# Building the low-digit one-hots of merged tiles for four windows at a time in `merged_counts`, with the matching stationary operand in `unit`

A Trainium2 kernel in raw Bass, reviewed for correctness before it was run.

## The reference

~~~python
import numpy as np
import jax
import jax.numpy as jnp
def _softmax(x, axis=-1):
    return jax.nn.softmax(x, axis=axis)
def _gelu(x):
    return jax.nn.gelu(x, approximate=True)
def _silu(x):
    return jax.nn.silu(x)
def _sigmoid(x):
    return jax.nn.sigmoid(x)
def _layernorm(x, axis=-1, eps=1e-05):
    m = jnp.mean(x, axis=axis, keepdims=True)
    v = jnp.var(x, axis=axis, keepdims=True)
    return (x - m) / jnp.sqrt(v + eps)
def _scatter_add(tgt, idx, src, axis=0):
    return tgt.at[idx].add(src)
def _segment_sum(src, seg, n):
    return jax.ops.segment_sum(src, seg, n)
kernel_name = 'mk_gnn_resnorm_d2_gnn_r8_460da1'
def setup_inputs(seed: int=0):
    np.random.seed(seed)
    _w = jnp.asarray
    def _rec_inputs():
        import jax
        import jax.numpy as jnp
        _gk = jax.random.key(seed)
        x = -0.000202 + 1 * jax.random.normal(jax.random.fold_in(_gk, 1), (12500, 64), jnp.float32)
        src = jax.random.randint(jax.random.fold_in(_gk, 2), (400000,), 0, 12500, jnp.int32)
        dst = jnp.minimum((12500 * jax.random.uniform(jax.random.fold_in(_gk, 3), (400000,)) ** 2.0).astype(jnp.int32), 99999)
        _o = jnp.argsort(dst, stable=True)
        src = src[_o]
        dst = dst[_o]
        edge_attr_3 = jax.random.uniform(jax.random.fold_in(_gk, 12), (400000, 3), jnp.float32, 0.0, 1)
        return (x, src, dst, edge_attr_3)
    x, src, dst, edge_attr_3 = _rec_inputs()
    def _L0_gnn_setup():
        import jax, jax.numpy as jnp
        import numpy as np
        N_NODES = 12500
        N_EDGES = 125000
        IN_DIM = 64
        OUT_DIM = 64
        ATTR_DIM = 3
        K = 3
        EPS = 1e-14
        def _gmm_conv(x, src, dst, edge_attr, g, mu, sigma, root_w, bias):
            E = edge_attr.shape[0]
            diff = edge_attr[:, None, :] - mu[None, :, :]
            gauss = jnp.exp(jnp.sum(-0.5 * diff * diff / (EPS + sigma[None] ** 2), axis=-1))
            xj = x[src] @ g
            msg = jnp.einsum('eko,ek->eo', xj.reshape(E, K, OUT_DIM), gauss)
            summed = jax.ops.segment_sum(msg, dst, num_segments=N_NODES)
            cnt = jax.ops.segment_sum(jnp.ones((E,), x.dtype), dst, num_segments=N_NODES)
            aggr = summed / jnp.maximum(cnt, 1.0)[:, None]
            return aggr + x @ root_w + bias
        key = jax.random.key(seed)
        ks = jax.random.split(key, 8)
        x = jax.random.normal(ks[0], (N_NODES, IN_DIM), dtype=jnp.float32)
        edge_index = jax.random.randint(ks[1], (2, N_EDGES), 0, N_NODES, dtype=jnp.int64)
        edge_attr = jax.random.uniform(ks[2], (N_EDGES, ATTR_DIM), dtype=jnp.float32)
        g = jax.random.normal(ks[3], (IN_DIM, K * OUT_DIM), dtype=jnp.float32) / np.sqrt(IN_DIM)
        mu = jax.random.normal(ks[4], (K, ATTR_DIM), dtype=jnp.float32) * 0.5
        sigma = jnp.ones((K, ATTR_DIM), dtype=jnp.float32)
        root_w = jax.random.normal(ks[5], (IN_DIM, OUT_DIM), dtype=jnp.float32) / np.sqrt(IN_DIM)
        bias = jnp.zeros((OUT_DIM,), dtype=jnp.float32)
        return {'x': x, 'edge_index': edge_index, 'edge_attr': edge_attr, 'g': g, 'mu': mu, 'sigma': sigma, 'root_w': root_w, 'bias': bias}
    _L0_gnn_all = _L0_gnn_setup()
    _L0_gnn_in = {k: v for k, v in _L0_gnn_all.items() if k in ('g', 'mu', 'sigma', 'root_w', 'bias')}
    del _L0_gnn_all
    def _L1_gnn_setup():
        import jax, jax.numpy as jnp
        import numpy as np
        N_NODES = 12500
        N_EDGES = 200000
        IN_F, HID_F, OUT_F = (64, 64, 64)
        def _sage_conv(h, W_self, W_neigh, b, edge_src, edge_dst, n_nodes):
            msg = h[edge_src]
            nbr_sum = jax.ops.segment_sum(msg, edge_dst, num_segments=n_nodes)
            deg = jax.ops.segment_sum(jnp.ones((edge_dst.shape[0],), h.dtype), edge_dst, num_segments=n_nodes)
            nbr_mean = nbr_sum / jnp.maximum(deg, 1.0)[:, None]
            return h @ W_self + nbr_mean @ W_neigh + b
        key = jax.random.key(seed)
        ks = jax.random.split(key, 9)
        s = 1.0 / np.sqrt(IN_F)
        return {'feats': jax.random.normal(ks[0], (N_NODES, IN_F), jnp.float32), 'W_self1': jax.random.normal(ks[1], (IN_F, HID_F), jnp.float32) * s, 'W_neigh1': jax.random.normal(ks[2], (IN_F, HID_F), jnp.float32) * s, 'b1': jax.random.normal(ks[3], (HID_F,), jnp.float32) * s, 'W_self2': jax.random.normal(ks[4], (HID_F, OUT_F), jnp.float32) * s, 'W_neigh2': jax.random.normal(ks[5], (HID_F, OUT_F), jnp.float32) * s, 'b2': jax.random.normal(ks[6], (OUT_F,), jnp.float32) * s, 'edge_src': jax.random.randint(ks[7], (N_EDGES,), 0, N_NODES, jnp.int64), 'edge_dst': jax.random.randint(ks[8], (N_EDGES,), 0, N_NODES, jnp.int64)}
    _L1_gnn_all = _L1_gnn_setup()
    _L1_gnn_in = {k: v for k, v in _L1_gnn_all.items() if k in ('W_self1', 'W_neigh1', 'b1', 'W_self2', 'W_neigh2', 'b2')}
    del _L1_gnn_all
    return {'x': x, 'src': src, 'dst': dst, 'edge_attr_3': edge_attr_3, 'L0_gnn_g': _L0_gnn_in['g'], 'L0_gnn_mu': _L0_gnn_in['mu'], 'L0_gnn_sigma': _L0_gnn_in['sigma'], 'L0_gnn_root_w': _L0_gnn_in['root_w'], 'L0_gnn_bias': _L0_gnn_in['bias'], 'L1_gnn_W_self1': _L1_gnn_in['W_self1'], 'L1_gnn_W_neigh1': _L1_gnn_in['W_neigh1'], 'L1_gnn_b1': _L1_gnn_in['b1'], 'L1_gnn_W_self2': _L1_gnn_in['W_self2'], 'L1_gnn_W_neigh2': _L1_gnn_in['W_neigh2'], 'L1_gnn_b2': _L1_gnn_in['b2']}
def reference(x, src, dst, edge_attr_3, L0_gnn_g, L0_gnn_mu, L0_gnn_sigma, L0_gnn_root_w, L0_gnn_bias, L1_gnn_W_self1, L1_gnn_W_neigh1, L1_gnn_b1, L1_gnn_W_self2, L1_gnn_W_neigh2, L1_gnn_b2):
    import jax
    import jax.numpy as jnp
    def _L0_gnn_ref(x, edge_index, edge_attr, g, mu, sigma, root_w, bias):
        import jax, jax.numpy as jnp
        import numpy as np
        N_NODES = 12500
        N_EDGES = 125000
        IN_DIM = 64
        OUT_DIM = 64
        ATTR_DIM = 3
        K = 3
        EPS = 1e-14
        def _gmm_conv(x, src, dst, edge_attr, g, mu, sigma, root_w, bias):
            E = edge_attr.shape[0]
            diff = edge_attr[:, None, :] - mu[None, :, :]
            gauss = jnp.exp(jnp.sum(-0.5 * diff * diff / (EPS + sigma[None] ** 2), axis=-1))
            xj = x[src] @ g
            msg = jnp.einsum('eko,ek->eo', xj.reshape(E, K, OUT_DIM), gauss)
            summed = jax.ops.segment_sum(msg, dst, num_segments=N_NODES)
            cnt = jax.ops.segment_sum(jnp.ones((E,), x.dtype), dst, num_segments=N_NODES)
            aggr = summed / jnp.maximum(cnt, 1.0)[:, None]
            return aggr + x @ root_w + bias
        src, dst = (edge_index[0], edge_index[1])
        h = x
        out = _gmm_conv(x, src, dst, edge_attr, g, mu, sigma, root_w, bias)
        return jax.nn.silu(out + h)
    def _L1_gnn_ref(feats, W_self1, W_neigh1, b1, W_self2, W_neigh2, b2, edge_src, edge_dst):
        import jax, jax.numpy as jnp
        import numpy as np
        N_NODES = 12500
        N_EDGES = 200000
        IN_F, HID_F, OUT_F = (64, 64, 64)
        def _sage_conv(h, W_self, W_neigh, b, edge_src, edge_dst, n_nodes):
            msg = h[edge_src]
            nbr_sum = jax.ops.segment_sum(msg, edge_dst, num_segments=n_nodes)
            deg = jax.ops.segment_sum(jnp.ones((edge_dst.shape[0],), h.dtype), edge_dst, num_segments=n_nodes)
            nbr_mean = nbr_sum / jnp.maximum(deg, 1.0)[:, None]
            return h @ W_self + nbr_mean @ W_neigh + b
        n = feats.shape[0]
        h = _sage_conv(feats, W_self1, W_neigh1, b1, edge_src, edge_dst, n)
        h = jax.nn.relu(h)
        return _sage_conv(h, W_self2, W_neigh2, b2, edge_src, edge_dst, n)
    edge_index = jnp.stack([src, dst])
    x = _layernorm(x + _L0_gnn_ref(x, edge_index, edge_attr_3, L0_gnn_g, L0_gnn_mu, L0_gnn_sigma, L0_gnn_root_w, L0_gnn_bias), axis=-1)
    x = _layernorm(x + _L1_gnn_ref(x, L1_gnn_W_self1, L1_gnn_W_neigh1, L1_gnn_b1, L1_gnn_W_self2, L1_gnn_W_neigh2, L1_gnn_b2, src, dst), axis=-1)
    return x
_drawn_inputs = setup_inputs
def setup_inputs(seed=0):
    import zlib
    import numpy as np
    out = dict(_drawn_inputs(seed))
    spreads = {'L0_gnn_sigma': (1.0, 0.2), 'L0_gnn_bias': (0.0, 0.1)}
    factors = {}
    for name, (base, spread) in spreads.items():
        noise = np.random.default_rng([zlib.crc32(name.encode()), seed]).standard_normal(out[name].shape)
        drawn = base * np.exp(spread * noise) if base else spread * noise
        out[name] = jnp.asarray(drawn.astype(out[name].dtype))
    for name, factor in factors.items():
        out[name] = (out[name] * factor).astype(out[name].dtype)
    return out
~~~

## The kernel before

This version passed the check below.

Parts that the change does not touch are left out, as marked.

~~~python
from contextlib import ExitStack
import concourse.bass as bass
from concourse import mybir
F32 = mybir.dt.float32
I32 = mybir.dt.int32
F16 = mybir.dt.float16
BF16 = mybir.dt.bfloat16
ALU = mybir.AluOpType
ACT = mybir.ActivationFunctionType
AX_X = mybir.AxisListType.X
P = 128
D = 64
K = 3
A = 3
LN_EPS = 1e-5
SIGMA_EPS = 1e-14
NT = 98
KB = 32
W = 4
JW = P // W
NU = JW // 2
RU = 4
U = 4
CB = KB // U
HB = NT // 2
HP = NT + 1
GW = NT * W
CW = HP * W
NW = NT * JW
AW = K * D + 1
TW = 3 * D
PK = 4096
DT = 2
T4 = 16
TM = 48
NI = (T4 - DT - 1) // 2
QC = DT + 1 + 6 * NI + 3
QM = QC + TM - T4
ORDER = list(range(DT + 1)) \
# ... lines 40 to 43 left out
LP = AT2 + 8
RE = 13896
ROWS = (1, 2, 1, 0)
RB = sum(ROWS)
T_WIN, T_B0, T_CHUNK, T_TILES, T_XT = 0, 11, 12, 12 + U, 12 + U + U // 2
PO = 256
T_X = T_XT + 1
TW_ = T_X + 2 * JW + 2
LW = JW // 2
BIG = float(1 << 23)
PIECES = 14
PARTS = ((0, 26), (26, 24), (50, 24), (74, 24))
def gnn_kernel(nc, x, src, dst, attr, g, mu, sigma, root_w, bias, w_self1, w_neigh1, b1,
               w_self2, w_neigh2, b2, out):
    N = x.shape[0]
    E = src.shape[0]
    NB = NT * KB
    GE = KB * P
    FULL = E // GE
    REST = E - FULL * GE
    LAST = N - (NT - 1) * P
    EVEN = FULL // 16 * 16
    PAD = NT * P - 1
    assert FULL == NT - 1 and 0 < REST < GE and REST % P == 0 and 0 < LAST < P and PAD >= N
    count = [nc.dram_tensor(f"count{k}", [3, n, P, NT, P], BF16).ap() for k, (_, n) in enumerate(PARTS)]
    idx_d = nc.dram_tensor("idx_d", [P, NB], I32).ap()
    cols_d = nc.dram_tensor("cols_d", [4, P, NB], F32).ap()
    tab_d = nc.dram_tensor("tab_d", [NT, TW_], I32).ap()
    win_d = nc.dram_tensor("win_d", [NT, JW], I32).ap()
    with ExitStack() as ctx:
        def sb(name, shape, dt=F32):
            return ctx.enter_context(nc.sbuf_tensor(name, shape, dt))
        def sem(name):
            return ctx.enter_context(nc.semaphore(name))
        rA = sb("rA", [P, NT * AW])
        rB = sb("rB", [P, 2 * HP * P // 2])
        gcol = sb("gcol", [P, NB + 2])
        locol = sb("locol", [P, NB + 2], BF16)
        rE = sb("rE", [P, RE])
        acc = rA[:].rearrange("p (t a) -> p t a", a=AW)
        stage = rB[:].bitcast(BF16).rearrange("p (s h n) -> p s h n", s=2, n=P)
        gath = rE[:, 0:2 * KB * D].rearrange("p (s b d) -> p s b d", s=2, d=D)
        o = 2 * KB * D
        wgath = rE[:, o:o + 2 * CB * AW].rearrange("p (s b a) -> p s b a", s=2, a=AW)
        o += 2 * CB * AW
        onehot = rE[:, o:o + 2 * CB * P].rearrange("p (s b n) -> p s b n", s=2, n=P)
        o += 2 * CB * P
        comp = rE[:, o:o + RU * 4 * CW // 2].bitcast(F16).rearrange("p (r b c) -> p r b c", r=2 * RU, b=2)
        o_lo = o + RU * 4 * CW // 2
        lo1h = rE[:, o_lo:o_lo + RU * 4 * P // 2].bitcast(F16).rearrange("p (r c b) -> p r c b", r=2 * RU, b=2)
        lo_flat = rE[:, o_lo:o_lo + RU * 4 * P // 2].bitcast(F16).rearrange("p (r w c) -> p r w c", r=2 * RU, w=2)
        assert o_lo + RU * 4 * P // 2 <= RE
        o_src = 2 * KB * D
        o_dst = o
        attr_nat = rA[0:NT, 0:A * GE].rearrange("p (e a) -> p e a", a=A)
        sq_nat = rA[0:NT, A * GE:(A + 1) * GE]
        wst = rA[:, 0:K * NB].rearrange("p (k b) -> p k b", k=K)
        w_nat = rB[0:NT, 0:K * GE].rearrange("p (k e) -> p k e", k=K)
        o = (A + 1) * GE
        same = rA[:, o:o + NB // 2].bitcast(BF16)[:, 0:E // P - 1]
        ones_t = rA[:, o + NB // 2:o + NB // 2 + NT]
        same_p = rA[:, o + NB // 2 + NT:o + NB // 2 + NT + 2]
        src_st = rE[:, 0:NB].bitcast(I32)
        src_nat = rE[0:NT, o_src:o_src + GE]
        hi_st = rE[:, o_src:o_src + NB].bitcast(I32)
        dst_nat = rE[0:NT, o_dst:o_dst + GE]
        hit_t = rE[0:NT, o_dst:o_dst + KB * NT].rearrange("p (k t) -> p k t", t=NT)
        hit_j = rE[0:NT, o_dst + KB * NT:o_dst + KB * NT + KB * JW].rearrange("p (k j) -> p k j", j=JW)
        sel = rE[0:NT, o_dst:o_dst + JW * JW].rearrange("p (e j) -> p e j", j=JW)
        sel2 = rE[0:NT, o_dst + JW * JW:o_dst + 2 * JW * JW].rearrange("p (e j) -> p e j", j=JW)
        o = o_dst + KB * (NT + JW)
        tabf, rank = rE[:, o:o + TW_], rE[:, o + TW_:o + TW_ + JW]
        o += TW_ + JW
        hist = rE[:, o:o + 2 * JW].rearrange("p (c j) -> p c j", c=2)
        tb = rE[:, o + 2 * JW:o + 8 * JW].rearrange("p (k j) -> p k j", j=JW)
        o += 8 * JW
        wj = rE[:, o:o + 2 * KB].bitcast(I32).rearrange("p (c k) -> p c k", c=2)
        wg = rE[:, o + 2 * KB:o + 4 * KB].rearrange("p (c k) -> p c k", c=2)
        near, rel, place = [rE[:, o + k * JW:o + (k + 1) * JW] for k in range(3)]
        assert o + 4 * KB <= RE
        dst_col = gcol[:, 0:NB]
        T1 = rB[:, 0:NT * TW // 2].bitcast(BF16).rearrange("p (t c d) -> p t c d", c=3, d=D)
        T2 = rE[:, 0:NT * TW // 2].bitcast(BF16).rearrange("p (t c d) -> p t c d", c=3, d=D)
        ring = rA[:, 0:2 * NT * P // 2].bitcast(BF16).rearrange("p (s h n) -> p s h n", s=2, n=P)
        x_all = rE[:, 600:600 + NT * D].rearrange("p (t d) -> p t d", d=D)
        o = 600 + NT * D
        cat0 = rE[:, o:o + 2048].rearrange("p (s t c) -> p s t c", s=2, t=4)
        catT0 = rE[:, o + 2048:o + 4096].rearrange("p (s h t c) -> p s h t c", s=2, h=2, t=4)
        z0 = rE[:, o + 4096:o + 4608].rearrange("p (s t d) -> p s t d", s=2, d=D)
        y0 = rE[:, o + 4608:o + 5120].rearrange("p (s t d) -> p s t d", s=2, d=D)
        assert o + 5120 <= RE
        f0 = rE[:, 0:GW // 2].bitcast(BF16)
        r1 = rE[:, 200:200 + GW]
        cat = gcol[:, 0:2 * P].rearrange("p (s c) -> p s c", s=2)
        catT = gcol[:, 256:256 + 2 * P].rearrange("p (s c) -> p s c", s=2)
        tot = gcol[:, 512:512 + 2 * D].rearrange("p (s d) -> p s d", s=2)
        zt = gcol[:, 640:640 + D]
        ht = gcol[:, 704:704 + D]
        rt = gcol[:, 768:768 + D]
        xt = gcol[:, 832:832 + D]
        ot = gcol[:, 896:896 + 2 * D].rearrange("p (s d) -> p s d", s=2)
        bst = gcol[:, 1024:1030]
        bag = gcol[:, 1032:1034]
        sd = gcol[:, 1036:1037]
        rs = gcol[:, 1038:1039]
        cols = sb("cols", [P, 2, 4, KB])
        idx = sb("idx", [P, 2, KB], I32)
        tab = sb("tab", [1, 2 * TW_], I32)
        ftab = sb("ftab", [1, JW], I32)
        tabw = sb("tabw", [P, TW_], I32)
        winw = sb("winw", [P, JW], I32)
        tri = sb("tri", [P, NT])
        cfg = sb("cfg", [1, 8], I32)
        musig = sb("musig", [P, 2, K * A])
        consts = sb("consts", [P, 4, K * A])
        iota = sb("iota", [P, P])
        iota_2 = sb("iota_2", [P, P, 2], F16)
        iota_h = sb("iota_h", [P, P], F16)
        iperm = sb("iperm", [P, GW], F16)
        pidx = sb("pidx", [P, 1])
        ident = sb("ident", [P, P])
        tile128 = sb("tile128", [P, NT])
        tile_g = sb("tile_g", [P, NT])
        win_g = sb("win_g", [P, JW])
        wbase = sb("wbase", [P, JW])
        hand = sb("hand", [P, 3])
        gr = sb("gr", [P, LP])
        gm = sb("gm", [P, LP])
        lr = sb("lr", [P, 2 * LP], BF16)
        fbase = sb("fbase", [P, 1])
        zero = sb("zero", [P, 2 * P], BF16)
        local = sb("local", [P, CB])
        bound = sb("bound", [P, NT])
        rcnt = tri
        bias_t = sb("bias_t", [P, 3, D])
        w0 = sb("w0", [P, 2, D])
        w1 = sb("w1", [P, D])
        w2 = sb("w2", [P, D])
        stat = sb("stat", [P, 4, NT])
        eps_t = sb("eps_t", [P, 1])
        bmx = sb("bmx", [P, KB])
        bmn = sb("bmn", [P, KB])
# ... lines 186 to 193 left out
        ci = sb("ci", [P, 2, U], I32)
        both, behind2, merged_i, parts_i, parts = sca, bmx, winw, wi, wf
        win_p = bmn
        pw = [ctx.enter_context(nc.psum_tensor(f"pw{i}", [P, 2, 512], F32)) for i in range(4)]
        pb = [pw[i // 2][:, i % 2, :] for i in range(8)]
        pu = [pw[0], pw[1], pw[3]]
        sums = pb[4:6]
        extra = pb[6]
# ... lines 202 to 277 left out
        FIELDS = 5
        nats = [src_nat, dst_nat] + [w_nat[:, k, :] for k in range(K)]
        stages = [src_st, dst_col] + [wst[:, k, :] for k in range(K)]
        QUADS = KB // 4
        def evacuate(eng, n, done):
# ... lines 283 to 285 left out
            i = pb[n % 4][:, 0:4 * NT].rearrange("p (k g) -> p k g", k=4)
            (eng.copy if eng is nc.scalar else eng.tensor_copy)(o, i).then_inc(done, 1)
        def on_act(n):
            return n < 2 * QUADS or n % 2 == 1
# ... lines 290 to 293 left out
        FIX = {n: f for f, n in enumerate(sorted({n for _, n in PARTS}))}
        assert len(FIX) == 2
        MU_DONE, ID_DONE, H_DONE = 1, 4, 7
        NORM = ((11, 0, 28), (18, 28, 56), (25, 56, 84), (27, 84, NT))
# ... lines 298 to 302 left out
        def _(sp):
# ... lines 304 to 395 left out
            def load_counts(part, t, s):
                with sp.Fori(0, planes, 1) as pl:
                    for h in range(2):
                        sp.wait_ge(d_fr[s][h], sp.snap(free[s], min_val=1, max_val=6 * NT))
                        sp.dma_start(ring[:, s, None, None, h * HB:(h + 1) * HB, :],
                                     count[part].rearrange("l t p h n -> p l t h n")[:, bass.ds(pl, 1), bass.ds(t, 1), h * HB:(h + 1) * HB, :]
# ... lines 402 to 411 left out
        def _(pool):
            pool.iota(iota[:], [[1, P]], base=0, channel_multiplier=0, allow_small_or_imprecise_dtypes=True).then_inc(s_const, 1)
            pool.wait_ge(s_const, 1)
            pool.iota(pidx[:], [[1, 1]], base=0, channel_multiplier=1, allow_small_or_imprecise_dtypes=True).then_inc(s_const, 1)
            pool.wait_ge(s_const, 2)
            pool.iota(iperm[:], [[1, NT], [NT, W]], base=0, channel_multiplier=0, allow_small_or_imprecise_dtypes=True).then_inc(s_const, 1)
            pool.wait_ge(s_const, 3)
            pool.iota(tile128[:], [[P, NT]], base=0, channel_multiplier=0, allow_small_or_imprecise_dtypes=True).then_inc(s_const, 1)
            pool.wait_ge(s_const, 4)
            pool.iota(tile_g[:], [[-GW * JW, NT]], base=0, channel_multiplier=0, allow_small_or_imprecise_dtypes=True).then_inc(s_const, 1)
            pool.wait_ge(s_const, 5)
            pool.iota(win_g[:], [[-GW, JW]], base=0, channel_multiplier=0, allow_small_or_imprecise_dtypes=True).then_inc(s_const, 1)
            pool.wait_ge(s_v, H_DONE)
            pool.wait_ge(s_src, 16)
# ... lines 426 to 444 left out
        def _(act):
# ... lines 446 to 493 left out
            def windows(i, s, last=False, merged=None, m=None):
                act.wait_ge(a_st[s], 16 * i + 1)
                act.sem_inc(s_tick[2], 1)
                for u in range(U):
# ... lines 498 to 508 left out
                    for jj in range(4):
                        j = 4 * u + jj
                        act.wait_ge(a_used, 2 * NU * i + (s * NU + j + RU + 1))
                        act.copy(stage[:, s, :, j * 2 * W:(j + 1) * 2 * W].rearrange("p h (w n) -> p w h n", w=2),
                                 pu[j % 3][:, :, 0:CW].rearrange("p w (h n) -> p w h n", n=W)).then_inc(a_evac, 1)
                        if ahead:
                            rows(s2, u2, jj)
# ... lines 516 to 615 left out
        def _(pe):
# ... lines 617 to 645 left out
            pe.wait_ge(s_pre_t, 1)
            pe.matmul(pb[5][0:NT, 0:2], tri[0:NT, :], top[0:NT, :], start=True, stop=True).then_inc(s_tile, 1)
            pe.wait_ge(s_same, 1)
            pe.matmul(pb[4][0:NT, 256:257], ones_t, same_p[:, 0:1], start=True, stop=True).then_inc(s_same, 1)
            for f in range(2, FIELDS):
                field(f)
# ... lines 652 to 657 left out
            for k in range(2):
                pe.matmul(sums[k][:, 0:AW], zero[:, 0:P], zero[:, 0:AW], start=True, stop=True).then_inc(a_comb[k], 1)
            oh = [pe.alloc_register(f"oh{k}") for k in range(2)]
            xr = pe.alloc_register("xr")
# ... lines 662 to 673 left out
            def pairs(bank, many, slot, before):
# ... lines 675 to 677 left out
                with pe.Fori(0, many, 1):
# ... lines 679 to 681 left out
                    for b in range(2):
                        ins = pe.matmul(bank[:, 0:CW], lo1h[:, bass.ds(r, 1), :, b].rearrange("p o c -> p (o c)"),
                                        comp[:, bass.ds(r, 1), b, :].rearrange("p o c -> p (o c)"), start=False, stop=False,
                                        skip_group_check=True)
                    ins.then_inc(x_used, 1)
                    pe.reg_add(xr, xr, 1)
            def rest(many):
                pe.wait_ge(x_add, pe.snap(xk, min_val=1, max_val=1 << 24))
                pairs(extra, many, lambda q: q % RU + RU, None)
                pe.reg_add(xk, xk, 1)
            def chunk(t, s, u):
# ... lines 693 to 697 left out
                pe.wait_ge(a_wg, U * t + (2 * U + u + 1))
                pe.sem_inc(s_tick[0], 1)
                pe.wait_ge(a_wgd, U * t + (2 * U + u + 1))
                pe.sem_inc(s_tick[0], 1)
                side = u % 2
                with pe.Fori(0, many, 1):
                    k = pe.snap(oh[side], min_val=1, max_val=1 << 24)
                    pe.wait_ge(a_oh[side], k + 1)
                    for bb in range(CB):
                        ins = pe.matmul(sums[side][:, 0:AW], onehot[:, side, bb, :], wgath[:, side, bb, :],
                                        start=(bb == 0), stop=(bb == CB - 1))
                    ins.then_inc(a_comb[side], 1)
                    pe.reg_add(oh[side], oh[side], 1)
            def evacuated(t, n):
                if n == 0:
                    pe.wait_ge(a_evac, t * NU + 2)
                elif n >= 3:
                    pe.wait_ge(a_evac, t * NU + n)
            def unit(t, n, pairs_w):
                evacuated(t, n)
                pe.wait_ge(a_pair, t * NU + (n + 1))
                for w in range(2):
                    if pairs_w == 0:
                        r = 2 * n % (2 * RU)
                        ins = pe.matmul(pu[n % 3][:, w, 0:CW], lo_flat[:, r, w, :], comp[:, r, w, :], start=True, stop=True)
                        if n % (NU // U) == 2 and w == 0:
                            ins.then_inc(a_chunk, 1)
                    for p in range(pairs_w):
                        r = ((2 * n + w) * pairs_w + p) % (2 * RU)
                        for b in range(2):
                            ins = pe.matmul(pu[n % 3][:, w, 0:CW], lo1h[:, r, :, b], comp[:, r, b, :],
                                            start=(p == b == 0), stop=(p == pairs_w - 1 and b == 1))
                            if n % (NU // U) == 2 and w == p == b == 0:
                                ins.then_inc(a_chunk, 1)
                ins.then_inc(a_used, 1)
            def next_of(t):
                return pe.snap((t + 1) % 2, min_val=0, max_val=1)
            def first_tile(t):
                s = pe.snap(t % 2, min_val=0, max_val=1)
                pe.wait_ge(a_col, 32 * t + 33)
                pe.sem_inc(s_tick[0], 1)
                for u in range(U):
                    if u % 2 == 0:
                        pe.load(many_w, tab[0:1, bass.ds(s * TW_ + (T_X + u // 2 * LW), LW)])
                    for n in range(u * NU // U, (u + 1) * NU // U):
                        evacuated(t, n)
                        pe.sem_inc(s_tick[0], 1)
                        for w in range(2):
                            pairs(pu[n % 3][:, w, :], part_of(many_w[(2 * n + w) % LW], 1, PK, NB // 2), lambda q: q % (2 * RU),
                                  a_chunk if n % (NU // U) == 2 and w == 0 else None)
                        pe.matmul(pu[n % 3][:, 1, 0:1], zero[:, 0:P], zero[:, 0:1], start=False, stop=False,
                                  skip_group_check=True).then_inc(a_used, 1)
                        if n % (NU // U) == 1:
                            chunk(t, s, u)
                pe.sem_inc(a_list, 1)
            def listed(s):
# ... lines 754 to 757 left out
                pe.sem_inc(a_list, 1)
            def tile_counts(t, pairs_w, late=True, s=None):
                other = next_of(t) if s is None else 1 - s
                s = pe.snap(t % 2, min_val=0, max_val=1) if s is None else s
                for u in range(U):
                    for n in range(u * NU // U, (u + 1) * NU // U):
# ... lines 764 to 766 left out
                        unit(t, n, pairs_w)
                        if late and n == 2 // max(1, pairs_w) - 1:
                            listed(other)
                        if n % (NU // U) == 1:
# ... lines 771 to 788 left out
            pe.wait_ge(s_bound, 1)
            pe.matmul(pb[5][0:1, 0:P], bound[:, 0:1], ident[:], start=True, stop=True).then_inc(s_bound, 1)
            pe.wait_ge(s_cfg, 5)
            planes = pe.value_load(cfg[0:1, 2:3], min_val=1, max_val=3)
# ... lines 793 to 839 left out
            for n in range(2):
# ... lines 841 to 864 left out
                def apply(t, s):
                    pe.wait_ge(m["ca"], t + 3)
                    pe.wait_ge(m["post"], t + 1)
                    pe.matmul(pb[4 + s][:, 0:D], catT[:, s, :], weights[:], start=True, stop=True).then_inc(m["mm"], 1)
                dense(0, 0)
                dense(1, 1)
# ... lines 871 to 880 left out
        def _(dve):
# ... lines 882 to 886 left out
            V = nc.vector
# ... lines 888 to 969 left out
            for c in range(2):
# ... lines 971 to 974 left out
                V.tensor_tensor(hit_j, iota[0:NT, None, 0:JW].broadcast_to([NT, KB, JW]),
                                wg[0:NT, c, :, None].broadcast_to([NT, KB, JW]), ALU.is_equal).then_inc(s_hit, 1)
            def gauss(j):
                k, a = divmod(j, A)
# ... lines 979 to 988 left out
            link(V.scalar_tensor_tensor(same, behind_d, float(TM * P), same, ALU.is_ge, ALU.mult))
            V.tensor_reduce(same_p[:, 0:1], same, AX_X, ALU.max).then_inc(s_same, 1)
            dve.wait_ge(s_hist, 2)
            for c in range(2):
# ... lines 993 to 1026 left out
            link(V.tensor_scalar(code, pairs, 1.5, None, ALU.is_gt))
            link(V.tensor_scalar(code, code, top[0:NT, 0:1], None, ALU.max))
            link(V.tensor_scalar(code, code, top[0:NT, 1:2], None, ALU.mult))
            link(V.tensor_scalar(code, code, 0.5, None, ALU.is_lt))
# ... lines 1031 to 1042 left out
            link(V.tensor_scalar(code, code, float(JW), None, ALU.mult))
            link(V.tensor_tensor(code, code, iota[0:NT, 0:JW], ALU.add))
            V.tensor_copy(winw[0:NT], hist[0:NT, 0, :])
            before = running(sca[0:NT, 0:1], scb[0:NT, 0:1])[:, 0, :]
            V.tensor_scalar(top[0:NT, 0:1], before[:, JW - 1:JW], 1.0, None, ALU.is_lt)
            V.tensor_scalar(tabf[0:NT, T_XT:T_X], before[:, JW - 1:JW], 1.0, None, ALU.max)
            link(V.tensor_tensor(at, before, flag, ALU.mult))
            slots = tabf[0:NT, T_X:TW_ - 2].rearrange("p (e f) -> p e f", f=2)
            link(V.tensor_tensor(sel, at[:, None, :].broadcast_to([NT, JW, JW]),
                                 rank[0:NT, :, None].broadcast_to([NT, JW, JW]), ALU.is_equal))
            for f, what in enumerate((code, rest)):
                link(V.tensor_tensor(sel2, sel, what[:, None, :].broadcast_to([NT, JW, JW]), ALU.mult))
                link(V.tensor_reduce(slots[:, :, f], sel2, AX_X, ALU.add))
            V.scalar_tensor_tensor(slots[:, 0, 0:1], top[0:NT, 0:1], float(JW), slots[:, 0, 0:1], ALU.mult, ALU.add)
            link(V.scalar_tensor_tensor(slots[:, 0, 1:2], top[0:NT, 0:1], float(NB), slots[:, 0, 1:2], ALU.mult, ALU.add))
            link(V.tensor_copy(tabw[0:NT], tabf[0:NT]))
            V.tensor_copy(tabw[0:DT, T_X:T_X + JW], winw[0:DT]).then_inc(s_tabw, 1)
            for j in range(2, K * A):
                gauss(j)
            dve.wait_ge(s_out0, 16)
            link(V.scalar_tensor_tensor(gcol[:, 0:NB], dst_col, float(NT), hi_st, ALU.mult, ALU.add))
            for n in range(2 * QUADS, FIELDS * QUADS):
                if not on_act(n):
                    evacuate(dve, n, s_evv)
            dve.wait_ge(s_tabw, 1)
            V.tensor_copy(iota_h[:], iota[:])
            V.tensor_scalar(win_p[:], iota[:, 0:JW], float(GW * P), None, ALU.mult)
            V.memset(comp[:].rearrange("p r b c -> p (r b) c")[:, :, GW:CW], 1.0)
            V.memset(gr[:], -1.0e6)
            V.memset(gm[:], -1.0e6)
            V.memset(lr[:], -1.0)
            V.memset(wgath[:, :, :, K * D:AW], 1.0).then_inc(a_ones, 1)
            V.memset(bound[:], 0.0)
            dve.wait_ge(s_outw, 16 * K)
            dve.wait_ge(s_eva, done_act(FIELDS * QUADS - 1))
            dve.wait_ge(s_evv, done_dve(FIELDS * QUADS - 1))
            link(V.memset(rA[:], 0.0))
            dve.sem_inc(a_add, 1)
            for k in range(2):
                dve.sem_inc(a_oh[k], 1)
            ck = dve.alloc_register("ck")
            cs = [dve.alloc_register(f"cs{k}") for k in range(2)]
            prev = [dve.alloc_register(f"prev{k}") for k in range(2)]
            xr = dve.alloc_register("xr")
            xk = dve.alloc_register("xk")
            many_w = [dve.alloc_register(f"many{k}") for k in range(LW)]
            xw = [dve.alloc_register(f"xw{k}") for k in range(2)]
            xn = dve.alloc_register("xn")
            dve.reg_mov(ck, 1)
            for k in range(2):
# ... lines 1093 to 1102 left out
            def ones_of(r, b, base):
                one = isinstance(r, int)
                V.tensor_tensor(lo1h[:, r] if one else lo1h[:, bass.ds(r, 1)].rearrange("p o c b -> p (o c) b"), iota_2[:],
                                locol[:, bass.ds(b, 2)][:, None, :].broadcast_to([P, P, 2]), ALU.is_equal)
                for h in range(2):
                    out_c = comp[:, r, h, 0:GW] if one else comp[:, bass.ds(r, 1), h, 0:GW].rearrange("p o c -> p (o c)")
                    if isinstance(base, float):
                        ins = V.tensor_scalar(out_c, iperm[:], base, gcol[:, bass.ds(b + h, 1)], ALU.add, ALU.is_equal)
                    else:
                        ins = V.tensor_scalar(out_c, iperm[:], gcol[:, bass.ds(b + h, 1)], base, ALU.subtract, ALU.is_equal)
                return ins
            def ones_at(r, j, at, even):
# ... lines 1115 to 1118 left out
                return ins
            def pairs_of(b0, many, base, free, slot):
                with dve.Fori(0, many, 1) as c:
                    q = dve.snap(xr, min_val=1, max_val=1 << 24)
                    r = slot(q)
                    dve.wait_ge(x_used, q + free)
                    b = nc.s_assert_within(b0 + c * 2, 0, NB, skip_runtime_bounds_check_because="b0 + 2 many <= NB + 1")
                    ones_of(r, b, base).then_inc(x_rdy, 1)
# ... lines 1127 to 1129 left out
            def rest_used():
                dve.wait_ge(x_used, dve.snap(xr, min_val=1, max_val=1 << 24) + (2 * RU - 1))
            words = [dve.alloc_register(f"word{k}") for k in range(T_X + 2)]
            def part_of(word, c, size, low, top):
# ... lines 1134 to 1141 left out
            def prepare(t, s, u):
# ... lines 1143 to 1155 left out
                with dve.Fori(0, many, 1) as c:
# ... lines 1157 to 1164 left out
                    dve.wait_ge(a_loc, k)
                    V.tensor_tensor(onehot[:, side], iota[:, None, :].broadcast_to([P, CB, P]),
                                    local[:, :, None].broadcast_to([P, CB, P]),
                                    ALU.is_equal).then_inc(a_oh[side], 1)
                    dve.reg_mov(prev[side], tile)
                    dve.reg_add(cs[side], cs[side], 1)
                    dve.reg_add(ck, ck, 1)
            def tile_base(t):
                return tile_g[:, t:t + 1] if isinstance(t, int) else tile_g[:, bass.ds(t, 1)]
            def at_hand(q, t, pairs_w):
                dve.wait_ge(a_pair, q * NU)
# ... lines 1176 to 1186 left out
                dve.sem_inc(s_tick[3], 1)
                dve.load(many_w[0:1], tab[0:1, bass.ds(s * TW_ + T_B0, 1)])
                b0 = nc.s_assert_within(dve.snap(many_w[0], min_val=0, max_val=NB - AT1), 0, NB - AT1,
                                        skip_runtime_bounds_check_because="the tables hold batches up to NB - AT1")
                V.tensor_scalar(gm[:, 0:AT1], gcol[:, bass.ds(b0, AT1)], tile_base(t), float(P), ALU.add, ALU.mult).then_inc(a_mrg, 1)
                merge_step(m, 1)
                V.tensor_tensor(gm[:, 0:AT1], gm[:, 0:AT1], locol[:, bass.ds(b0, AT1)], ALU.add).then_inc(a_mrg, 1)
            def merge(m):
                merge_step(m, 3)
                V.tensor_tensor(both[:], both[:], win_p[:, None, :].broadcast_to([P, 2, JW]), ALU.subtract).then_inc(a_mrg, 1)
                merge_step(m, 4)
                V.tensor_scalar(behind2[:], both[:, 0, :], 0.0, BIG, ALU.is_lt, ALU.mult).then_inc(a_mrg, 1)
                merge_step(m, 5)
                V.tensor_tensor(both[:, 0, :], both[:, 0, :], behind2[:], ALU.add).then_inc(a_mrg, 1)
                merge_step(m, 6)
                V.tensor_tensor(merged_i[:], both[:, 0, :], both[:, 1, :], ALU.min).then_inc(a_mrg, 1)
                merge_step(m, 7)
                V.tensor_scalar(parts_i[:, 0, :], merged_i[:], 7, None, ALU.logical_shift_right)
                V.tensor_scalar(parts_i[:, 1, :], merged_i[:], P - 1, None, ALU.bitwise_and).then_inc(a_mrg, 1)
                merge_step(m, 8)
            def merged_counts(q, t, s=None, behind=2, following=None):
                other = slot_of(q + 1) if s is None else 1 - s
                s = slot_of(q) if s is None else s
                dve.wait_ge(a_pair, q * NU)
                V.tensor_copy(parts[:], parts_i[:]).then_inc(a_hand, 1)
                words_of(q, s)
                dve.wait_ge(a_hand, q + (1 - DT))
                for u in range(U):
                    for n in range(u * NU // U, (u + 1) * NU // U):
                        free = n + 1 if behind < 2 else max(n + 1, min(n + 3, 4))
                        dve.wait_ge(a_used, q * NU + free)
                        r = 2 * n % (2 * RU)
                        for w in range(2):
                            j = 2 * n + w
                            V.tensor_scalar(lo_flat[:, r, w, :], iota_h[:], parts[:, 1, j:j + 1], None, ALU.is_equal)
                            ins = V.tensor_scalar(comp[:, r, w, 0:GW], iperm[:], parts[:, 0, j:j + 1], None, ALU.is_equal)
                        ins.then_inc(a_pair, 1)
                        if n == 1:
                            listed(q - 1, other)
                            base_of(q, t)
                        if n % (NU // U) == 1:
                            prepare(q, s, u)
                        if following is not None:
                            merge_between(n, q, following, other)
                for k in range(2):
                    dve.reg_mov(xw[k], words[T_X + k])
                dve.reg_mov(xn, words[T_XT])
            def merge_between(n, q, following, other):
                t, m = following
                if n == 6:
                    merge_ahead(q + 1, t, m, other)
                if n == NU - 2:
                    merge(m)
            def base_of(q, t):
                V.tensor_scalar(wbase[:], win_g[:], tile_base(t), None, ALU.add).then_inc(a_base, 1)
                dve.wait_ge(a_base, q + 1)
                dve.sem_inc(s_tick[3], 1)
            def bound_of(t, s):
                V.tensor_reduce(bound[:, t:t + 1] if isinstance(t, int) else bound[:, bass.ds(t, 1)],
                                stage[:, bass.ds(s, 1), NT, :].rearrange("p o n -> p (o n)"), AX_X, ALU.max).then_inc(a_bnd, 1)
            def first_tile(t):
                s = slot_of(t)
                words_of(t, s)
                base_of(t, t)
                for u in range(U):
                    if u % 2 == 0:
                        dve.load(many_w, tab[0:1, bass.ds(s * TW_ + (T_X + u // 2 * LW), LW)])
                    for n in range(u * NU // U, (u + 1) * NU // U):
                        for w in range(2):
                            word = many_w[(2 * n + w) % LW]
                            pairs_of(part_of(word, 0, PK, 0, NB - 2), part_of(word, 1, PK, 1, NB // 2),
                                     float(GW * (2 * n + w)) if t == 0 else wbase[:, 2 * n + w:2 * n + w + 1], 0, lambda q: q % (2 * RU))
                        if n % (NU // U) == 1:
                            prepare(t, s, u)
# ... lines 1261 to 1263 left out
            def listed(t, s):
                with dve.Fori(0, dve.snap(xn, min_val=1, max_val=JW), 1) as e:
                    v = dve.snap(xw[0], min_val=JW, max_val=(1 << 24) - 1)
                    j = dve.snap(v % JW, min_val=0, max_val=JW - 1)
                    b0, many = dve.snap(xw[1], min_val=0, max_val=NB), dve.snap(v // JW, min_val=1, max_val=NB // 2)
                    dve.wait_ge(a_used, t * NU + (NU + RU))
                    dve.sem_inc(s_tick[3], 1)
                    rest_of(b0, many, wbase[:, bass.ds(j, 1)])
# ... lines 1272 to 1274 left out
                    counts = stage[:, bass.ds(s, 1), :, bass.ds(j * W, W)].rearrange("p o h n -> p (o h) n")
                    V.tensor_tensor(counts, extra[:, 0:CW].rearrange("p (h n) -> p h n", n=W), counts, ALU.add).then_inc(x_add, 1)
                    dve.reg_add(xk, xk, 1)
                dve.wait_ge(x_add, dve.snap(xk, min_val=1, max_val=1 << 24))
                bound_of(t, s)
            def tile_counts(q, t, pairs_w, late=True, s=None, following=None):
                other = slot_of(q + 1) if s is None else 1 - s
                s = slot_of(q) if s is None else s
# ... lines 1283 to 1286 left out
                for u in range(U):
                    for n in range(u * NU // U, (u + 1) * NU // U):
                        dve.wait_ge(a_used, q * NU + (n + 1 + RU - RU // pairs_w))
                        for w in range(2):
                            j = 2 * n + w
# ... lines 1292 to 1309 left out
            for t in range(DT):
                first_tile(t)
            dve.wait_ge(x_used, dve.snap(xr, min_val=1, max_val=1 << 24) + (2 * RU - 1))
            dve.sem_inc(a_pair, DT * NU)
            tile_counts(DT, DT, 2, late=False, s=0, following=(TM, 0))
# ... lines 1315 to 1405 left out
            GR = [(c, c % 2, min(4, NT - 4 * c)) for c in range(25)]
            def scale(c, s, n):
                if c >= 2:
                    dve.wait_ge(e_tr, c - 1)
                V.tensor_tensor(cat0[:, s, 0:n, 0:K * D], acc[:, 4 * c:4 * c + n, 0:K * D],
                                rcnt[:, 4 * c:4 * c + n, None].broadcast_to([P, n, K * D]), ALU.mult).then_inc(e_cat, 1)
            def biased(c, s, n):
                dve.wait_ge(e_mm, c + 1)
                V.tensor_tensor(z0[:, s, 0:n, :], pb[6 + s][:, 0:n * D].rearrange("p (t d) -> p t d", d=D),
                                bias_t[:, 0:1, :].broadcast_to([P, n, D]), ALU.add).then_inc(e_z, 1)
            def residual(c, s, n):
                dve.wait_ge(e_y, c + 1)
# ... lines 1418 to 1448 left out
            PARTS_N = 7
# ... lines 1450 to 1466 left out
            for n in range(2):
# ... lines 1468 to 1486 left out
                def hidden(t, s, i):
                    dve.wait_ge(m["mm"], t + 3)
                    V.tensor_tensor(zt, pb[4 + s][:, 0:D], bias_t[:, 1, :], ALU.add).then_inc(d_st, 1)
                    dve.wait_ge(d_st, t * 4 + 1)
                    V.tensor_scalar(piece_of(T2, t, 0), zt, 0.0, None, ALU.max).then_inc(d_st, 1)
                    dve.wait_ge(d_st, t * 4 + 2)
                    dve.wait_ge(m["post"], t + 2)
                    V.scalar_tensor_tensor(rt, zt, 0.0, piece_of(T2, t, 0), ALU.max, ALU.subtract).then_inc(d_st, 1)
                    dve.wait_ge(d_st, t * 4 + 3)
                    V.tensor_copy(piece_of(T2, t, 1), rt).then_inc(d_st, 1)
# ... lines 1497 to 1528 left out
_INS = ["x", "src", "dst", "edge_attr_3", "L0_gnn_g", "L0_gnn_mu", "L0_gnn_sigma", "L0_gnn_root_w", "L0_gnn_bias",
        "L1_gnn_W_self1", "L1_gnn_W_neigh1", "L1_gnn_b1", "L1_gnn_W_self2", "L1_gnn_W_neigh2", "L1_gnn_b2"]
def kernel(**inputs):
# ... lines 1532 to 1536 left out
    for name in _INS:
        a = np.ascontiguousarray(inputs[name])
        arrays[f"in_{name}"] = a
        args.append(nc.dram_tensor(f"in_{name}", a.shape, mybir.dt.from_np(a.dtype), kind="ExternalInput").ap())
    shape = arrays["in_x"].shape
    args.append(nc.dram_tensor("out", shape, F32, kind="ExternalOutput").ap())
# ... lines 1543 to 1546 left out
~~~

## The change

For tiles counted in merged form, the Vector engine built one 128-wide one-hot of the low digit per window with a `tensor_scalar`, two per unit. The change builds four windows in one fp16 `tensor_tensor`, comparing a replicated iota `iota_4` with a four-column slice of an fp16 key `lo_key`. TensorE then takes its stationary operand as every fourth element of the block. The waits on `a_used` are raised because two consecutive units now share one block.

~~~diff
--- before.py
+++ after.py
@@ -90,9 +90,9 @@
         o += 2 * CB * P
         comp = rE[:, o:o + RU * 4 * CW // 2].bitcast(F16).rearrange("p (r b c) -> p r b c", r=2 * RU, b=2)
         o_lo = o + RU * 4 * CW // 2
         lo1h = rE[:, o_lo:o_lo + RU * 4 * P // 2].bitcast(F16).rearrange("p (r c b) -> p r c b", r=2 * RU, b=2)
-        lo_flat = rE[:, o_lo:o_lo + RU * 4 * P // 2].bitcast(F16).rearrange("p (r w c) -> p r w c", r=2 * RU, w=2)
+        lo_four = rE[:, o_lo:o_lo + RU * 4 * P // 2].bitcast(F16).rearrange("p (h r c w) -> p h r c w", h=2, r=2, w=4)
         assert o_lo + RU * 4 * P // 2 <= RE
         o_src = 2 * KB * D
         o_dst = o
         attr_nat = rA[0:NT, 0:A * GE].rearrange("p (e a) -> p e a", a=A)
@@ -157,9 +157,10 @@
         musig = sb("musig", [P, 2, K * A])
         consts = sb("consts", [P, 4, K * A])
         iota = sb("iota", [P, P])
         iota_2 = sb("iota_2", [P, P, 2], F16)
-        iota_h = sb("iota_h", [P, P], F16)
+        iota_4 = sb("iota_4", [P, P, 4], F16)
+        lo_key = sb("lo_key", [P, JW], F16)
         iperm = sb("iperm", [P, GW], F16)
         pidx = sb("pidx", [P, 1])
         ident = sb("ident", [P, P])
         tile128 = sb("tile128", [P, NT])
@@ -718,9 +719,9 @@
                 pe.wait_ge(a_pair, t * NU + (n + 1))
                 for w in range(2):
                     if pairs_w == 0:
                         r = 2 * n % (2 * RU)
-                        ins = pe.matmul(pu[n % 3][:, w, 0:CW], lo_flat[:, r, w, :], comp[:, r, w, :], start=True, stop=True)
+                        ins = pe.matmul(pu[n % 3][:, w, 0:CW], lo_four[:, r // 4, 0, :, n % 2 * 2 + w], comp[:, r, w, :], start=True, stop=True)
                         if n % (NU // U) == 2 and w == 0:
                             ins.then_inc(a_chunk, 1)
                     for p in range(pairs_w):
                         r = ((2 * n + w) * pairs_w + p) % (2 * RU)
@@ -1064,9 +1065,9 @@
             for n in range(2 * QUADS, FIELDS * QUADS):
                 if not on_act(n):
                     evacuate(dve, n, s_evv)
             dve.wait_ge(s_tabw, 1)
-            V.tensor_copy(iota_h[:], iota[:])
+            V.tensor_copy(iota_4[:], iota[:, :, None].broadcast_to([P, P, 4]))
             V.tensor_scalar(win_p[:], iota[:, 0:JW], float(GW * P), None, ALU.mult)
             V.memset(comp[:].rearrange("p r b c -> p (r b) c")[:, :, GW:CW], 1.0)
             V.memset(gr[:], -1.0e6)
             V.memset(gm[:], -1.0e6)
@@ -1207,19 +1208,22 @@
             def merged_counts(q, t, s=None, behind=2, following=None):
                 other = slot_of(q + 1) if s is None else 1 - s
                 s = slot_of(q) if s is None else s
                 dve.wait_ge(a_pair, q * NU)
+                V.tensor_copy(lo_key[:], parts_i[:, 1, :])
                 V.tensor_copy(parts[:], parts_i[:]).then_inc(a_hand, 1)
                 words_of(q, s)
                 dve.wait_ge(a_hand, q + (1 - DT))
                 for u in range(U):
                     for n in range(u * NU // U, (u + 1) * NU // U):
-                        free = n + 1 if behind < 2 else max(n + 1, min(n + 3, 4))
+                        free = n + 2 - n % 2 if behind < 2 else max(n + 2 - n % 2, min(n + 3, 4))
                         dve.wait_ge(a_used, q * NU + free)
                         r = 2 * n % (2 * RU)
+                        if n % 2 == 0:
+                            V.tensor_tensor(lo_four[:, r // 4, 0], iota_4[:],
+                                            lo_key[:, None, 2 * n:2 * n + 4].broadcast_to([P, P, 4]), ALU.is_equal)
                         for w in range(2):
                             j = 2 * n + w
-                            V.tensor_scalar(lo_flat[:, r, w, :], iota_h[:], parts[:, 1, j:j + 1], None, ALU.is_equal)
                             ins = V.tensor_scalar(comp[:, r, w, 0:GW], iperm[:], parts[:, 0, j:j + 1], None, ALU.is_equal)
                         ins.then_inc(a_pair, 1)
                         if n == 1:
                             listed(q - 1, other)
~~~

## The check

The check is the build for the chip, then a run in the instruction-level simulator with its race detector on. The run must end, and the outputs must be finite and agree with the reference within bounds. The ways it can end:

A. it passes
B. a data race: two accesses to the same memory (SBUF, PSUM or DRAM) that nothing orders, a PSUM bank conflict among them
C. a semaphore race: a wait that different increments can meet, or an increment or clear that is not ordered with a wait and can change what the wait sees
D. deadlock or hang: instructions wait on each other for ever, whether the build finds the cycle, the simulator stops, or the run times out
E. NaN or inf turns up in an output or on the way
F. wrong values: finite, but they differ from the reference by more than the check allows
G. a read of memory that was never written or still holds another tile's data, or an access out of bounds
H. the build refuses the kernel: no space, an operand or instruction that the hardware rules do not allow, or a check of the builder such as low-precision accumulation
I. the chip stops the program with an error

## The review, before the run

**Layout.** The region holds 2048 fp16 elements per partition, and `lo_four` splits them as 2·2·128·4. `lo_four[:, h, 0]` starts at element 1024·h and is 512 long, so it covers `lo1h` slots 0–1 or 4–5. With `r = 2 * n % 8`, units n = 0, 1 use h = 0 and units 2, 3 use h = 1. The column `n % 2 * 2 + w` of the block built from `lo_key[..., 2 * n:2 * n + 4]` is window 2n+w for both units of a pair. The last slice is 28:32, inside JW = 32.

**Write before read.** The block is written at even n, ahead of the `comp` writes whose last one increments `a_pair`. Unit n waits `a_pair >= t * NU + (n + 1)`, and unit n+1 waits for more. The removed `lo_flat` writes relied on the same in-order completion.

**Block reuse inside a merged tile.** The consumer `act.wait_ge(a_used, ... + j + RU + 1)` shows that `a_used` reaches q·16+k+5 once unit k of tile q is done. At even n the block was last read by units n-4 and n-3, so q·16+n+2 is needed, and `n + 2 - n % 2` gives it. At odd n only the `comp` slot of unit n-4 is rewritten, which needs n+1, and the formula gives that.

**Entering a merged tile.**
- After a merged tile, n = 0 needs unit 13 (+2) and n = 2 needs unit 15 (+4). Both are given.
- After a one-pair tile, slots 0–1 need unit 12 and slots 4–5 need unit 14. Both are covered.
- After a two-pair tile, n = 0 needs unit 14 (+3) and n = 2 needs unit 15 (+4). The `max` gives 3 and 4.

**Leaving a merged tile.** `tile_counts` is unchanged and waits for `n + 1 + RU - RU // pairs_w`.
- With `pairs_w` = 2 this is +3 and then +4. Units 12–13 are done before slots 0–3 are rewritten, and unit 15 before slots 4–7.
- With `pairs_w` = 1 it would be +1 at n = 0, which does not cover unit 13 still reading slots 0–1. With no other wait behind it, that would be a race.
- `QC = DT + 1 + 6 * NI + 3` gives 39 mixed positions with 13 two-pair tiles and 26 merged ones. Tile 2 is followed by tile 48 (`following=(TM, 0)`). If the natural pattern is merged, merged, two-pair, tile 15 directly precedes tile 16. The tail of `ORDER` is not visible. This place deserves the least trust.

**`listed` inside a merged tile.** It runs after n = 1 and uses slots 4–7, once `a_used` covers the whole previous tile. The h = 0 block sits in slots 0–1, so it is not touched. The h = 1 block is first written at n = 2, after the rest pairs have been consumed, as the old slot 4 was.

**`lo_key`.** The Trainium skill's VectorE page says a same-engine read after write needs a semaphore. The copy precedes the `parts` copy that increments `a_hand`, and the wait on `a_hand` comes before the first use. Overwriting it is safe after `wait_ge(a_pair, q * NU)`. `parts_i` was completed through `merge_step(m, 8)`.

**Deadlock.** The even waits ask for at most one unit more. Unit n-3 needs pairs and one-hots that the Vector engine issued earlier, including the `prepare` at `n % 4 == 1`. At n = 2 `listed` has already waited for unit 15. No cycle appears, and no increments changed.

**Numerics and initialisation.** The key is `merged_i & 127`, exact in fp16, and the high digit stays fp32 in `parts`. All 512 elements of a block are written before any read, and `iota_4` is filled during setup.

**Operands.** All inputs start at partition 0. The stationary step of 4 is a wider form of the existing step of 2 in `lo1h[:, r, :, b]`.

**Space.** SBUF grows by 1024 + 64 - 256 = 832 bytes per partition. The visible tensors already exceed the default usable size named on the Trainium skill's SBUF page, and the scratch setting is among the hidden lines, so a small risk remains.

Chances: A 0.77, B 0.10, C 0.01, D 0.02, E 0.01, F 0.02, G 0.01, H 0.05, I 0.01.

Forecast: A.

## The result

The version passed the check. It also gave the right result on a Trainium2 chip.

## Why

The version passed the check and gave the right result on the chip. The counts below show why the printed lines hold together, one kind of exit aside.

**Reuse of the shared block.** Vector writes `lo_four[:, r // 4, 0]` at even n, and TensorE reads it in units n and n+1. The ScalarE wait on `2 * NU * i + (s * NU + j + RU + 1)` shows that `a_used` stands at q·16+k+5 once unit k of tile q is done. A wait for q·16+free therefore covers units up to free−5.

At n = 4 the new `n + 2 - n % 2` gives 6, so units 0 and 1, both readers of the h = 0 block, are done. At n = 6 the old `n + 1` would give 7, so unit 3 could still be reading while the block is rewritten. That slip would be a data race (not run). At odd n no block is written, and n+1 is enough for the `comp` slot.

**Entry into a merged tile.**
- After a merged tile, n = 0 gets at least 2 (unit 13) and n = 2 gets at least 4 (unit 15). These are the last readers of the two blocks.
- After a two-pair tile, slots 0–3 belong to unit 14 and slots 4–7 to unit 15. `max(n + 2 - n % 2, min(n + 3, 4))` gives 3 and then 4, which cover exactly those units.
- After a one-pair tile, units 12 and 14 hold slots 0–1 and 4–5. The waits for 2 and 4 go past both.

**Exit from a merged tile.** `tile_counts` waits for `n + 1 + RU - RU // pairs_w`. For two pairs this is 3 at n = 0 and 4 at n = 1, which cover units 14 and 15. Units 12 and 13 are thus done before slots 0–3 are overwritten, and units 14 and 15 before slots 4–7.

For one pair it is 1 at n = 0, which covers units up to 12, while unit 13 may still read slots 0–1. The printed wait alone would not order a merged tile followed by a one-pair tile. The run passed with the race detector on. Either `ORDER` has no such neighbours or a left-out line orders them, and the printed code does not settle which.

**Write before read.** The block is issued before the `comp` writes of unit n, and only the last of those carries `then_inc(a_pair, 1)`. TensorE waits `a_pair` ≥ t·16+n+1. The removed `lo_flat` writes relied on the same in-order completion, and `a_pair` still rises once per unit.

**The new key.** `lo_key` is copied before `parts`, whose copy increments `a_hand`. The wait on `a_hand` follows before the first one-hot. The overwrite for the next tile comes after `dve.wait_ge(a_pair, q * NU)`, hence after the last unit's writes. Placing the `lo_key` copy after that increment would have left its first read with no wait behind it (not run).

**Layout and numerics.** Column `n % 2 * 2 + w` of the block, built at even n from the slice `2 * n:2 * n + 4`, is window 2n+w of whichever of the two units reads it. Using `w` alone would give odd units the digits of the even unit, and wrong sums (not run). The key is masked with `P - 1`, so it is at most 127 and exact in fp16.

**The `listed` call.** It uses slots 4–7 after the `a_used` wait has covered the whole previous tile. The block in slots 4–5 is first written at n = 2. The lines that consume the rest pairs are partly left out, and the clean run speaks for them.

**Stricter waits.** At n = 6 Vector waits for unit 3. By then it has already issued the pairs, the `listed` work and the `prepare` of n = 1 that TensorE meets before unit 3. The run ended, so no cycle closed.

**Space.** The 832 extra bytes per partition fit, since the build went through.

## On a chip

The simulator pass alone would leave open whether the chip keeps a same-engine write and read apart as the waits intend. The Trainium skill's VectorE page reports stale reads where no semaphore lies between two Vector instructions, and here the code puts `a_hand` between the `lo_key` copy and its use. The chip run gave the right result; whether the step-4 stationary operand or the larger compare changes the speed is shown by nothing here.

## The review in hindsight

The forecast was right. The deciding step was turning `a_used` into unit numbers through ScalarE's `j + RU + 1`, then checking each last reader: "At even n the block was last read by units n-4 and n-3, so q·16+n+2 is needed". The same arithmetic settled entry from all three kinds of tile and exit into a two-pair tile.

The review also marked a place that the printed lines cannot close: "With `pairs_w` = 1 it would be +1 at n = 0, which does not cover unit 13 still reading slots 0–1." It assumed a "natural pattern" for the order of tiles and said that the tail of `ORDER` was not visible. The pass is consistent with that reading but does not confirm the pattern itself. The space risk was stated with the right 832 bytes, and the build resolved it.

The deadlock paragraph is thin. It names what unit n-3 depends on and the case n = 2, and says no cycle appears, without counting a late unit against ScalarE's evacuation. The conclusion still held.

## What to carry to other kernels

When two pipeline steps begin to share one buffer, the release wait must cover both readers, the later one included, unless another wait or an explicit drain orders the later one. Convert the semaphore value into a step number and test it with real numbers, at the steady state and at every kind of neighbour before and after. A wait left unchanged in a neighbouring routine may have been enough only for the old, smaller footprint. If the safety then rests on the order of tiles, that order should be checked or asserted.
